# A change to a kernel

A Trainium2 kernel in raw Bass. Each change is traced through the code before it is run; then its result is given, and at the end why.

## The inputs

From the reference program:

~~~python
kernel_name = 'mk_gnn_preln_d2_gnn_r32_90ce99'
~~~

The reference program's inputs, by name, type and shape:

~~~text
x: float32 [3125, 128]
src: int32 [53125]
dst: int32 [53125]
edge_attr_64: float32 [53125, 64]
edge_weight: float32 [53125]
L0_gnn_W_lin: float32 [128, 128]
L0_gnn_b_lin: float32 [128]
L0_gnn_W_edge: float32 [64, 128]
L0_gnn_b_edge: float32 [128]
L1_gnn_W1: float32 [128, 128]
L1_gnn_b1: float32 [128]
L1_gnn_W2: float32 [128, 128]
L1_gnn_b2: float32 [128]
~~~

## The kernel

This version passes the check below. Parts that the changes do not touch are left out, as marked.

~~~python
from contextlib import ExitStack
import concourse.bass as bass
from concourse import mybir
F32 = mybir.dt.float32
BF16 = mybir.dt.bfloat16
I32 = mybir.dt.int32
ALU = mybir.AluOpType
ACT = mybir.ActivationFunctionType
P = 128
BANK = 512
def build_graph_layers(nc, x, src, dst, edge_attr, edge_weight, W_lin, b_lin, W_edge, b_edge,
                       W1, b1, W2, b2, out):
    N, D = x.shape
    E, DE = edge_attr.shape
    T = -(-N // P)
    NP = T * P
    NR = N - (T - 1) * P
    C = -(-E // P)
    ER = E - (C - 1) * P
    K = 4
    PL = C // K
    LROW = K * P
    LR = E - (PL - 1) * LROW
    DX = DE + 2
    NB = -(-NP // BANK)
# ... lines 26 to 33 stand in the diff
    UNITS = C // UNIT
    assert C % UNIT == 0 and T % 2 == 1
    table = nc.dram_tensor("node_table", [NP, D], F32, kind="Internal").ap()
    records = nc.dram_tensor("records", [T * P * TC, REC], F32, kind="Internal").ap()
    wmat = nc.dram_tensor("wmat", [NP, N], F32, kind="Internal").ap()
    with ExitStack() as ctx:
        def sb(name, shape, dt=F32):
            return ctx.enter_context(nc.sbuf_tensor(name, shape, dt))
        def sem(name):
            return ctx.enter_context(nc.semaphore(name))
        def psum(name, shape, dt=F32):
            return ctx.enter_context(nc.psum_tensor(name, shape, dt))
        x_sb = sb("x_sb", [P, T, D])
        z_sb = sb("z_sb", [P, T, D])
# ... lines 48 to 51 left out
        arena = sb("arena", [P, 4 * NP])
        rows = arena[:, :].rearrange("p (a m n) -> p a m n", a=2, m=2)
        wslot = arena[:, :].rearrange("p (k n) -> p k n", k=4)
        iota_n = arena[:, 0:NP]
# ... lines 56 to 64 stand in the diff
        last_row = sb("last_row", [P, NR])
        ohd = sb("ohd", [P, 4, P])
        ohs = sb("ohs", [P, 4, P])
        ohw = sb("ohw", [P, 4, P])
        second = sb("second", [P, 2, 2 * P + DX])
        hslot = sb("hslot", [P, 4, D])
        iotaF = sb("iotaF", [P, P])
        iotaD = sb("iotaD", [P, P])
        pcol = sb("pcol", [P, 1])
        ident = sb("ident", [P, P])
# ... lines 75 to 77 left out
        spread = sb("spread", [T, T, P], BF16)
        zeros = sb("zeros", [P, BANK])
        ones_col = sb("ones_col", [P, 1])
        listI = sb("listI", [P, 2, LROW + 1], I32)
        listF = sb("listF", [P, 3, LROW])
        scratch = sb("scratch", [P, 9 * C])
        ti = scratch[:, 0:3 * C].bitcast(I32).rearrange("p (k c) -> p k c", k=3)
        tf = scratch[:, 3 * C:9 * C].rearrange("p (k c) -> p k c", k=6)
        parts = [scratch[:, q * (NP // 2):(q + 1) * (NP // 2)].bitcast(BF16) for q in range(2)]
        parts.append(sumT[:, 0:NP // 2].bitcast(BF16))
        shiB = sb("shiB", [P, C], BF16)
        dhiB = sb("dhiB", [P, C], BF16)
        cumB = sb("cumB", [T, C], BF16)
        before = sb("before", [P, C])
        bad = sb("bad", [P, 4])
# ... lines 93 to 99 stand in the diff
        bufI = sb("bufI", [1, T], I32)
        unitF = sb("unitF", [1, T])
        unitI = sb("unitI", [1, T + 1], I32)
        flagI = sb("flagI", [1, 1], I32)
# ... lines 104 to 110 left out
        be = sb("be", [P, D])
        w1 = sb("w1", [P, D])
        w2 = sb("w2", [P, D])
        b1s = sb("b1s", [P, D])
        b2s = sb("b2s", [P, D])
        stats = sb("stats", [P, T, 6])
# ... lines 117 to 122 stand in the diff
        coef = sb("coef", [P, 2, T])
        sel = sb("sel", [P, 1])
        acc = psum("acc", [P, 8 * BANK])
        work = [acc[:, (6 + q) * BANK:(7 + q) * BANK] for q in range(2)]
# ... lines 127 to 136 stand in the diff
        hi_ready = sem("hi_ready")
        oh_src_ready = sem("oh_src_ready")
        oh_dst_ready = sem("oh_dst_ready")
        tot_done = sem("tot_done")
# ... lines 141 to 152 left out
        ln_std = sem("ln_std")
        z_ready = sem("z_ready")
# ... lines 155 to 163 left out
        stage_in = [sem(f"stage_in{k}") for k in range(NSTG)]
        scattered = [sem(f"scattered{k}") for k in range(NSTG)]
# ... lines 166 to 174 left out
        parts_ready = sem("parts_ready")
# ... lines 176 to 192 left out
        deg_sqrt = sem("deg_sqrt")
        out_done = sem("out_done")
        dve_chain = sem("dve_chain")
        fast_chain = sem("fast_chain")
# ... lines 197 to 205 stand in the diff
        EDGE_ADDS = (4, 8, 12, 16, 20)
        FROM = 3
        ADD = 1
        PIECES = 6 * 2 * 3
        def pieces_at(j):
            twos = PIECES - (TC - FROM)
            first = max(0, j - FROM) + min(max(0, j - FROM), twos)
# ... lines 213 to 233 left out
        def build_tiles(eng, body):
            for par in range(2):
                body(0, par)
            with eng.Fori(1, T // 2) as tt:
                for par in range(2):
                    body(tt, par)
            body(T // 2, 0)
# ... lines 241 to 263 stand in the diff
            sp.dma_start(we[0:DE, :], W_edge).then_inc(weights_in, 16)
            sp.dma_start(we[DE:DE + 1, :], b_lin.rearrange("(a d) -> a d", a=1)).then_inc(weights_in, 16)
# ... lines 266 to 294 stand in the diff
                        stage_load(n + 1, k)
                def next_units(first, end):
                    with sp.If(first < end):
                        with sp.Fori(first, end) as n:
                            refill(n, range(NSTG))
                def unit(t):
# ... lines 301 to 308 stand in the diff
                def tile_records(t, par):
                    first, end = unit(t), unit(t + 1)
                    with sp.If(first < end):
                        next_units(first, end - 1)
# ... lines 313 to 323 left out
                ends = [sp.value_load(tailI[0:1, q:q + 1], min_val=1, max_val=2 * NSTG) for q in range(2)]
                for n in range(2 * NSTG):
                    k = n % NSTG
                    sp.wait_ge(scattered[k], (UNITS - 1 + n // NSTG) * 16 * STG)
# ... lines 328 to 335 left out
                for r in range(2):
                    def load_weights(q, c):
                        k = slot_of(r, c)
                        sp.wait_ge(w_used, q * 4 + (c + 1 + r * T))
# ... lines 340 to 347 stand in the diff
                        sp.wait_ge(chunk_done, 2 * i + k + 1)
                        sp.dma_start(erow[:, k, 0:DE], edge_attr[bass.ds(i * (2 * P) + k * P, P), :]).then_inc(erow_in[k], 16)
                sp.wait_ge(chunk_done, C - 1)
                sp.dma_start(erow[:, 0, 0:DE], edge_attr[(C - 2) * P:(C - 1) * P, :]).then_inc(erow_in[0], 16)
                sp.wait_ge(chunk_done, C)
                sp.dma_start(erow[0:ER, 1, 0:DE], edge_attr[(C - 1) * P:E, :]).then_inc(erow_in[1], 16)
                for r in range(3):
                    sp.wait_ge(z_ready, r + 1)
                    if r:
                        sp.wait_ge(sum_done, (r + 1) * NB)
                    sp.dma_start(table.rearrange("(t p) f -> p t f", p=P), z_sb[:, :, :]).then_inc(table_out, 16)
                    sp.wait_ge(table_out, 16 * (r + 1))
            for g in range(NB):
                sp.wait_ge(rows_done, 2 * NB + g + 1)
                lo, hi = group(g)[0], group(g)[-1] + 1
                if hi == T:
                    sp.dma_start(out[(T - 1) * P:N, :], z_sb[0:NR, T - 1, :]).then_inc(out_done, 16)
                else:
                    sp.dma_start(out[lo * P:hi * P, :].rearrange("(t p) f -> p t f", p=P), z_sb[:, lo:hi, :]).then_inc(out_done, 16)
# ... lines 367 to 406 stand in the diff
                        scatter(k, c, ER if k == NSTG - 1 and c == STG - 1 else P)
            with pool.Else():
                pool.iota(iota_n, [[1, NP]], base=0, channel_multiplier=0,
                          allow_small_or_imprecise_dtypes=True).then_inc(gen_consts, 1)
                pool.memset(erow[:, :, :], 1.0).then_inc(gen_consts, 1)
                for r in range(3):
                    pool.wait_ge(table_out, 16 * (r + 1))
                    with pool.Fori(0, HALF) as i:
                        for k in range(2):
                            pool.wait_ge(idx_ready, 2 * i + k + 1 + r * C)
                            pool.wait_ge(msg_ready, 2 * i + k + 1 + r * C)
                            pool.sem_inc(pool_turn, 1)
                            pool.indirect_dma_start(
                                out=gath[:, k, :], out_offset=None, in_=table[:, :],
# ... lines 421 to 428 stand in the diff
                    act.activation(dstT[0:n, lo:hi], acc[0:n, lo:hi], ACT.Copy).then_inc(sum_copied, 1)
            fast = sorted_fits(act)
            with act.If(fast):
                def weigh(tt, u):
# ... lines 433 to 435 left out
                    act.wait_ge(ohd_ready, tt * (2 * TC) + u + 1)
                    act.activation(ohw[:, s, :], ohs[:, s, :], ACT.Copy,
                                   scale=rec[:, (u // TC) % 2, j, DE + 1:DE + 2]).then_inc(ohw_ready, 1)
                AHEAD = 2
                def take_last(t):
                    act.wait_ge(last_added, t)
                    act.activation(last_row[:, :], work[0][:, 3 * P:3 * P + NR], ACT.Copy).then_inc(last_taken, 1)
                def store_row(tt, par, q):
# ... lines 444 to 446 left out
                    act.dma_start(wmat[bass.ds(tt * (2 * P) + par * P, P), cols], rows[:, par, 1, cols]).then_inc(w_out[par], 16)
                def tile(tt, par):
                    t = tt * 2 + par
                    first = isinstance(tt, int) and tt == 0 and par == 0
                    before_ = (tt, 0) if par else (tt - 1, 1)
                    for j in range(TC):
# ... lines 453 to 463 left out
                        act.wait_ge(built, tt * (2 * TC) + (u + 5))
                        if j == 4 and not first:
                            take_last(tt * 2 + par)
                        if j == TC - 1:
                            act.activation(second[:, par, 0:2 * P], work[j % 2][:, 0:2 * P], ACT.Copy).then_inc(rec_free, 1)
                            act.activation(second[:, par, 2 * P:2 * P + DX], work[j % 2][:, 2 * P:2 * P + DX],
                                           ACT.Copy).then_inc(evac, 1)
                            continue
                        n = nodes_of(j)
# ... lines 473 to 478 stand in the diff
                build_tiles(act, tile)
                for q in range(STORES):
                    store_row(T // 2, 0, q)
# ... lines 482 to 484 left out
                for g, (lo, hi) in enumerate(banks):
                    if g < NB - 1:
                        act.activation(sumT[:, lo:hi], acc[:, lo:hi], ACT.Copy).then_inc(sum_copied, 1)
                    act.wait_ge(edge_t, g + 1)
                    act.activation(edgeT[0:DX, lo:hi], work[g % 2][0:DX, 0:hi - lo], ACT.Copy).then_inc(sum_copied, 1)
                    if g == 1:
                        act.wait_ge(w_out[0], 16 * STORES * (T // 2 + 1))
                        act.sem_inc(w_stored, 1)
                act.wait_ge(sum_copied, 2 * NB - 1)
                act.sem_inc(sum_copied, 1)
# ... lines 495 to 500 left out
            act.activation(std[:, :], std[:, :], ACT.Sqrt).then_inc(ln_std, 1)
            for r in range(2):
                with act.If(fast):
                    def scale_rows(q, c):
                        k, t = slot_of(r, c), q * 4 + c
                        act.wait_ge(w_used, t + (1 + r * T))
                        if r == 0:
                            act.activation(hslot[:, k, :], row_of(x_sb, t), ACT.Relu, bias=coef[:, 1, bass.ds(t, 1)],
                                           scale=coef[:, 0, bass.ds(t, 1)]).then_inc(h_ready, 1)
                        else:
                            act.wait_ge(rows_done, q + (NB + c // 4 + 1))
                            act.activation(hslot[:, k, :], row_of(z_sb, t), ACT.Relu,
                                           scale=dinv[:, bass.ds(t, 1)]).then_inc(h_ready, 1)
                    def row_of(a, t):
                        return a[:, bass.ds(t, 1), :].rearrange("p a f -> p (a f)")
                    if r == 0:
                        act.wait_ge(coef_ready, 1)
                    weight_tiles(act, scale_rows)
# ... lines 519 to 532 stand in the diff
                mm = pe.matmul(tot, pick[:, T - 1 - j:2 * T - 1 - j], oh_src[:, j, :], start=(j == 0), stop=(j == T - 1))
            mm.then_inc(tot_done, 1)
            pe.wait_ge(cum_ready, 1)
            for j in range(T):
                if j >= 4:
                    pe.wait_ge(rank_taken, j - 3)
                o = acc[:, (j % 4) * BANK:(j % 4) * BANK + C]
                pe.matmul(o, triB[:, :], oh_src[:, j, :], start=True, stop=False)
                pe.matmul(o, spread[:, j, :], cumB[:, :], start=False, stop=True).then_inc(rank_done, 1)
# ... lines 542 to 552 stand in the diff
            for g in range(G):
                mm = pe.matmul(acc[0:T, 4 * BANK:4 * BANK + T], ident[0:G * T, g * T:(g + 1) * T],
                               cnt[0:G * T, g * T:(g + 1) * T], start=(g == 0), stop=(g == G - 1))
            mm.then_inc(count_done, 1)
# ... lines 557 to 560 left out
            pe.matmul(acc[0:1, 6 * BANK + 64:6 * BANK + 65], bad[:, 2:3], ones_col[:, :], start=True, stop=True).then_inc(bad_done, 1)
# ... lines 562 to 565 left out
            def chunk_sums(r):
                n = DX if r == 0 else P
                clear_sums(n, banks)
                with pe.Fori(0, HALF) as i:
                    for k in range(2):
# ... lines 571 to 578 left out
                        for lo, hi in banks:
                            mm = pe.matmul(acc[0:n, lo:hi], lhs, onehot[:, k, lo:hi], start=False, stop=False,
                                           skip_group_check=True)
                        mm.then_inc(chunk_done, 1)
                if r >= 2:
                    for t in range(T):
                        mm = pe.matmul(acc[:, t * P:(t + 1) * P], z_sb[:, t, :], ident[:, :], start=False,
                                       stop=False, skip_group_check=True)
                else:
                    mm = pe.matmul(acc[0:n, NP - P:NP], zeros[:, 0:n], zeros[:, 0:P], start=False, stop=False,
                                   skip_group_check=True)
                mm.then_inc(sum_done, 1)
                pe.wait_ge(sum_done, r * NB + 1)
                pe.sem_inc(sum_done, NB - 1)
            def project(r, g):
                for t in group(g):
                    cols = slice(t * P, (t + 1) * P)
                    mm = pe.matmul(acc[:, cols], sumT[:, cols], (wl, w1, w2)[r][:, :], start=True, stop=(r > 0))
                    if r == 0:
                        mm = pe.matmul(acc[:, cols], edgeT[0:DX, cols], we[0:DX, :], start=False, stop=True)
                mm.then_inc(proj_done, 1)
            fast = sorted_fits(pe)
            with pe.If(fast):
                pe.sem_inc(built, 4)
                pe.sem_inc(row_summed, 2)
                clear_sums(P, banks[:6])
                pe.wait_ge(parts_ready, 1)
# ... lines 606 to 612 left out
                def sum_row_last(t, par):
                    for q in range(3):
                        mm = pe.matmul(work[0][:, 3 * P:3 * P + NR], parts[q][:, bass.ds(t * P, P)],
# ... lines 616 to 618 left out
                def chunk(tt, par, j):
# ... lines 620 to 628 left out
                    for n in pieces[:1]:
                        mm = sum_row(tt * 2 + (par - 1), 1 - par, n)
# ... lines 631 to 660 left out
                def turn_edges(g):
                    if g >= 2:
                        pe.wait_ge(sum_copied, 2 * g - 2)
                    for t in group(g):
                        mm = pe.transpose(work[g % 2][0:DX, (t % 4) * P:(t % 4 + 1) * P], edge_acc[:, t, :], ident[:, :])
# ... lines 666 to 674 left out
            with pe.Else():
# ... lines 676 to 679 left out
                for t in range(T):
                    mm = pe.matmul(acc[:, 7 * BANK + t:7 * BANK + t + 1], edgeT[0:DX, t * P:(t + 1) * P], sel[0:DX, :],
                                   start=True, stop=True)
                mm.then_inc(deg_done, 1)
# ... lines 684 to 687 left out
            for r in range(1, 3):
                with pe.If(fast):
                    def weigh_tile(q, c):
# ... lines 691 to 694 left out
                        for b, (lo, hi) in enumerate(banks):
                            hi = min(hi, N)
                            first = isinstance(q, int) and t == 0
                            if first:
                                pe.wait_ge(rows_done, (r - 1) * NB + b + 1)
                            mm = pe.matmul(acc[:, lo:hi], hslot[:, k, :], wslot[:, k, lo:hi], start=first,
                                           stop=False, skip_group_check=True)
                            if isinstance(q, int) and t == T - 1:
                                mm.then_inc(sum_done, 1)
                        if not (isinstance(q, int) and t == T - 1):
                            mm.then_inc(w_used, 1)
                        else:
                            pe.wait_ge(sum_done, (r + 2) * NB)
                            pe.sem_inc(w_used, 1)
                    weight_tiles(pe, weigh_tile)
                with pe.Else():
                    pe.wait_ge(rows_done, r * NB)
                    pe.wait_ge(z_ready, r + 1)
# ... lines 713 to 717 left out
        def _(dve):
            def chained(done):
                count = [0]
                def link(ins):
                    count[0] += 1
                    ins.then_inc(done, 1)
                    dve.wait_ge(done, count[0])
                return link
            link, link_fast, link_general = chained(dve_chain), chained(fast_chain), chained(general_chain)
            def wide(col):
                return col.unsqueeze(2).broadcast_to([P, T, D])
# ... lines 729 to 754 stand in the diff
            dve.tensor_copy(shiB[:, :], ti[:, 2, :])
            dve.tensor_copy(dhiB[:, :], listI[:, 0, 0:C])
            dve.tensor_copy(tf[:, S_HI, :], ti[:, 2, :]).then_inc(hi_ready, 1)
            dve.tensor_copy(tf[:, D_HI, :], listI[:, 0, 0:C]).then_inc(hi_ready, 1)
            dve.wait_ge(hi_ready, 2)
            for j in range(T):
                dve.tensor_scalar(oh_src[:, j, :], shiB[:, :], float(j), None, ALU.is_equal).then_inc(oh_src_ready, 1)
            dve.wait_ge(pool_consts, 6)
            dve.tensor_scalar(ti[:, 0, :], ti[:, 0, :], P - 1, None, ALU.bitwise_and)
            dve.tensor_scalar(ti[:, 1, :], ti[:, 1, :], P - 1, None, ALU.bitwise_and)
            dve.tensor_tensor(tf[:, D_LO, :], tf[:, S_HI, :], tf[:, D_HI, :], ALU.is_equal)
            dve.tensor_scalar(tf[:, WR, :], tf[:, S_HI, :], -1.0 / P, T / P, ALU.mult, ALU.add)
            link(dve.scalar_tensor_tensor(out=tf[:, S_HI, :], in0=tf[:, D_HI, :], scalar=float(P * TC), in1=tf[:, S_HI, :],
                                          op0=ALU.mult, op1=ALU.add))
# ... lines 769 to 775 stand in the diff
            link(last)
            tot = acc[0:T, 7 * BANK:7 * BANK + C]
            dve.wait_ge(tot_done, 1)
            link(dve.tensor_copy(tf[0:T, POS, :], tot))
# ... lines 780 to 784 left out
            dve.tensor_copy(cumB[:, :], ti[0:T, 2, :]).then_inc(cum_ready, 1)
            for j in range(T):
                dve.wait_ge(rank_done, j + 1)
                if j >= 2:
                    dve.wait_ge(rank_taken, j - 1)
# ... lines 790 to 798 stand in the diff
            dve.tensor_scalar(listI[:, 0, 0:C], ti[:, 2, :], P - 1, None, ALU.bitwise_and)
            link(dve.tensor_scalar(listI[:, 1, 0:C], ti[:, 2, :], P, None, ALU.bitwise_and))
            dve.tensor_copy(tf[:, WR, :], listI[:, 0, 0:C])
            link(dve.tensor_copy(tf[:, POS, :], listI[:, 1, 0:C]))
            link(dve.scalar_tensor_tensor(out=tf[:, S_HI, :], in0=tf[:, WR, :], scalar=float(TC), in1=tf[:, S_HI, :],
# ... lines 804 to 815 stand in the diff
            dve.tensor_reduce(rowsum[:, :], acc[0:T, 4 * BANK:4 * BANK + T], mybir.AxisListType.X, ALU.add).then_inc(rowsum_ready, 1)
            link(dve.scalar_tensor_tensor(out=cnt[0:T, 0:T], in0=ident[0:T, 0:T], scalar=-float(P),
                                          in1=acc[0:T, 4 * BANK:4 * BANK + T], op0=ALU.mult, op1=ALU.add))
            link(dve.tensor_reduce(bad[0:T, 1:2], cnt[0:T, 0:T], mybir.AxisListType.X, ALU.max))
            link(dve.tensor_scalar(bad[0:T, 1:2], bad[0:T, 1:2], -float(P), 0.0, ALU.add, ALU.max))
            link(dve.tensor_tensor(bad[:, 2:3], bad[:, 0:1], bad[:, 1:2], ALU.add))
            dve.wait_ge(cum_done, 1)
            ends = acc[0:1, 6 * BANK:6 * BANK + T]
# ... lines 824 to 834 stand in the diff
                                          op0=ALU.mult, op1=ALU.add))
            dve.tensor_scalar(heldI[:, :], heldI[:, :], NSTG, 1, ALU.add, ALU.max)
            link(dve.tensor_scalar(unitF[:, 0:1], unitI[:, T - 3:T - 2], float(UNITS - 2), None, ALU.is_gt))
            link(dve.tensor_tensor(bad[0:1, 2:3], bad[0:1, 2:3], unitF[:, 0:1], ALU.add))
# ... lines 839 to 857 stand in the diff
                dve.tensor_copy(slotF[:, k, :], metaP[:, :, bass.ds(2 * i + k, 1)].rearrange("p f a -> p (f a)")).then_inc(ew_ready, 1)
            def one_hot(k):
                dve.tensor_scalar(onehot[:, k, :], iota_n, slotF[:, k, 0:1], None, ALU.is_equal).then_inc(oh_ready, 1)
            def weigh_rows(r):
                with dve.Fori(0, HALF) as i:
                    for k in range(2):
# ... lines 864 to 866 left out
                        dve.tensor_copy(slotI[:, k, :], metaP[:, 1, bass.ds(2 * i + k, 1)]).then_inc(idx_ready, 1)
# ... lines 868 to 870 left out
                        dve.tensor_scalar(msg[:, k, :], gath[:, k, :], ones_col[:, :] if r == 0 else slotF[:, k, 2:3],
                                          None, ALU.mult).then_inc(msg_ready, 1)
            fast = sorted_fits(dve)
# ... lines 874 to 885 stand in the diff
                    par, j, s = (u // TC) % 2, u % TC, u % 4
                    r = rec[:, par, j, :]
                    if j == 0:
                        dve.wait_ge(rec_in[par], tt * 16 + (16 + 16 * (u // (2 * TC))))
                    dve.wait_ge(built, tt * (2 * TC) + (u + 1))
                    dve.tensor_scalar(ohd[:, s, :], iotaD[:, :], r[:, DE + 3:DE + 4], None, ALU.is_equal)
                    ins = dve.tensor_scalar(ohs[:, s, :], iotaF[:, :], r[:, DE + 2:DE + 3], None, ALU.is_equal)
                    if j in WEIGHED:
                        ins = dve.tensor_scalar(ohw[:, s, :], iotaF[:, :], r[:, DE + 2:DE + 3], r[:, DE + 1:DE + 2],
                                                ALU.is_equal, ALU.mult)
                    ins.then_inc(ohd_ready, 1)
                AHEAD = 3
                def tile(tt, par):
                    t = tt * 2 + par
                    for j in range(TC):
                        u = par * TC + j
                        first = isinstance(tt, int) and tt == 0 and par == 0
# ... lines 903 to 910 left out
                def add_second(t, par):
                    dve.wait_ge(evac, t * TC + TC)
                    at = rows[:, par, :, bass.ds(t * P, P)]
                    dve.tensor_tensor(at, at, second[:, par, 0:2 * P].rearrange("p (m n) -> p m n", m=2),
                                      ALU.add).then_inc(row_ready, 1)
                    at = edge_acc[:, bass.ds(t, 1), :].rearrange("p a f -> p (a f)")
                    dve.wait_ge(edge_added, t + 2)
                    dve.tensor_tensor(at, at, second[:, par, 2 * P:2 * P + DX], ALU.add).then_inc(second_added, 1)
                def add_edges(t, par, q):
# ... lines 920 to 922 left out
                    ins = dve.tensor_tensor(edge_acc[:, part, :], edge_acc[:, part, :], edge_row[:, par, part, :], ALU.add)
                    if q == len(EDGE_ADDS) - 1:
                        ins.then_inc(edge_added, 1)
                def add_last(t):
                    dve.wait_ge(last_taken, t + 1)
                    dve.tensor_tensor(sumT[:, 6 * BANK:N], sumT[:, 6 * BANK:N], last_row[:, :],
                                      ALU.add).then_inc(last_added, 1)
# ... lines 930 to 938 left out
            with dve.Else():
                dve.sem_inc(chunk_done, 2)
# ... lines 941 to 1025 left out
~~~

## The check

Each version is built for the chip and then run in the instruction-level simulator with its race detector on. The run must end, and the outputs must be finite and agree with the reference within bounds. A version can fail by a data race, a semaphore race, a deadlock, NaN or inf, wrong values, a read of memory that it has not written, or a refusal by the build. The simulator fills memory that was never written with NaN and refuses most reads of bytes that still belong to an earlier tile. The race detector takes semaphore waits and drains, with what follows from them, as order. Queue order serves between TensorE's matmuls and transposes, except in the row-tile case below; on another engine it does not order a compute instruction's write after an earlier compute instruction's read, whatever the distance. It also counts as data races, when nothing orders them, two engines on one PSUM bank and 32-partition quadrant, reads included; two matmuls from different row tiles of one tiling mode into one bank and quadrant; and two Pool instructions in which different Q7 cores both read or both write the same 16 partitions, the cores being counted from each operand's start partition. A wait on an engine's compute instruction covers its earlier compute instructions. Most reads of SBUF or PSUM bytes last written under another tensor's name are refused, padding included.

## Change 1, to the kernel above

~~~diff
--- before.py
+++ after.py
@@ -26,8 +26,10 @@
     EPS = 1e-5
     assert C % K == 0 and PL <= P and D == P and DX <= P
     TC = T + 1
-    MX = 6
-    REC = DE + MX
+    MX = 5
+    REC = DE + 4
+    ROW = DE + MX
+    LEAD = (PL - 1) // 16 * 16
     STG = 4
     NSTG = 4
     UNIT = STG * NSTG
@@ -56,9 +58,9 @@
         onehot = arena[:, NP:3 * NP].rearrange("p (k n) -> p k n", k=2)
         arena_b = arena[:, :].bitcast(BF16)
         oh_src = arena_b[:, 0:T * C].rearrange("p (j c) -> p j c", j=T)
-        oh_dst = arena_b[:, T * C:2 * T * C]
+        oh_dst = arena_b[:, T * C:2 * T * C].rearrange("p (j c) -> p j c", j=T)
         rec = sb("rec", [P, 2, TC, REC])
-        stage = sb("stage", [P, NSTG, STG, REC])
+        stage = sb("stage", [P, NSTG, STG, ROW])
         metaX = sb("metaX", [P, C, MX])
         metaP = sb("metaP", [P, 3, C])
         edge_acc = sb("edge_acc", [P, T, DX])
@@ -93,7 +95,6 @@
         cnt = sb("cnt", [P, 5 * T])
         rowsum = sb("rowsum", [T, 1])
         upto = sb("upto", [T, T])
-        wholeI = sb("wholeI", [1, 1], I32)
         heldI = sb("heldI", [1, T], I32)
         tailI = sb("tailI", [1, 2], I32)
         bufF = sb("bufF", [1, T])
@@ -117,6 +118,7 @@
         mv = sb("mv", [P, T, 2])
         std = sb("std", [P, T])
         rstd = sb("rstd", [P, T])
+        shift = sb("shift", [P, T])
         deg = sb("deg", [P, T])
         degpos = sb("degpos", [P, T])
         dinv = sb("dinv", [P, T])
@@ -127,10 +129,22 @@
         x_in = sem("x_in")
         lists_in = sem("lists_in")
         weights_in = sem("weights_in")
+        next_in = sem("next_in")
+        edge_w_in = sem("edge_w_in")
+        list_pads = sem("list_pads")
+        rec_zero = sem("rec_zero")
         pads_set = sem("pads_set")
+        pos_ready = sem("pos_ready")
+        meta_kept = sem("meta_kept")
+        edge_w_t = sem("edge_w_t")
+        first_part = sem("first_part")
+        rest_ready = sem("rest_ready")
+        second_part = sem("second_part")
+        ln_shift = sem("ln_shift")
+        ident_set = sem("ident_set")
         pool_consts = sem("pool_consts")
         consts = sem("consts")
-        zeros_out = [sem(f"zeros_out{k}") for k in range(2)]
+        zeros_out = sem("zeros_out")
         bias_sum = sem("bias_sum")
         lists_f = sem("lists_f")
         lists_t = sem("lists_t")
@@ -197,9 +211,8 @@
         general_chain = sem("general_chain")
         pool_turn = sem("pool_turn")
         HALF = C // 2
-        ZT = T // 2 + 1
         FIRST = 1
-        ZL = T - 1 - FIRST * NSTG
+        PIECE = 5
         WEIGHED = range(2, TC, 3)
         BY_ACT = TC - len(WEIGHED)
         STORES = 4
@@ -241,23 +254,21 @@
         @block.sync
         def _(sp):
             full = (PL - 1) * LROW
-            sp.wait_ge(pads_set, 3)
-            for f, a in ((1, dst), (0, src)):
-                sp.dma_start(listI[0:PL - 1, f, 0:LROW], a[0:full].rearrange("(p n) -> p n", n=LROW)).then_inc(lists_in, 16)
-                sp.dma_start(listI[PL - 1:PL, f, 0:LR], a[full:E].rearrange("(p n) -> p n", p=1)).then_inc(lists_in, 16)
+            def load_rows(to, a, done):
+                sp.dma_start(to[0:LEAD, 0:LROW], a[0:LEAD * LROW].rearrange("(p n) -> p n", n=LROW)).then_inc(done, 16)
+                sp.dma_start(to[LEAD:PL - 1, 0:LROW],
+                             a[LEAD * LROW:full].rearrange("(p n) -> p n", n=LROW)).then_inc(done, 16)
+                sp.dma_start(to[PL - 1:PL, 0:LR], a[full:E].rearrange("(p n) -> p n", p=1)).then_inc(done, 16)
+            sp.wait_ge(list_pads, 3)
+            load_rows(listI[:, 0, :], src, lists_in)
+            load_rows(listI[:, 1, :], dst, lists_in)
+            load_rows(listF[:, 2, :], edge_weight, edge_w_in)
             sp.dma_start(listI[0:PL - 1, 1, LROW:LROW + 1],
                          dst[LROW:full + 1:LROW].rearrange("(p n) -> p n", n=1),
-                         allow_slow_non_contiguous=True).then_inc(lists_in, 16)
-            sp.dma_start(listF[0:PL - 1, 2, :], edge_weight[0:full].rearrange("(p n) -> p n", n=LROW)).then_inc(lists_in, 16)
-            sp.dma_start(listF[PL - 1:PL, 2, 0:LR], edge_weight[full:E].rearrange("(p n) -> p n", p=1)).then_inc(lists_in, 16)
+                         allow_slow_non_contiguous=True).then_inc(next_in, 16)
             sp.dma_start(x_sb[:, 0:T - 1, :], x[0:(T - 1) * P, :].rearrange("(t p) f -> p t f", p=P)).then_inc(x_in, 16)
-            sp.wait_ge(pads_set, 6)
+            sp.wait_ge(pads_set, 2)
             sp.dma_start(x_sb[0:NR, T - 1, :], x[(T - 1) * P:N, :]).then_inc(x_in, 16)
-            def zero_records(first, end):
-                for t in range(first, end):
-                    sp.dma_start(records[t * P * TC:(t + 1) * P * TC, :].rearrange("(p j) r -> p j r", p=P),
-                                 rec[:, 1, :, :]).then_inc(zeros_out[t >= ZT], 16)
-            zero_records(0, ZL)
             sp.dma_start(wl[:, :], W_lin).then_inc(weights_in, 16)
             sp.dma_start(w1[:, :], W1).then_inc(weights_in, 16)
             sp.dma_start(w2[:, :], W2).then_inc(weights_in, 16)
@@ -266,29 +277,34 @@
             sp.dma_start(be[DE:DE + 1, :], b_edge.rearrange("(a d) -> a d", a=1)).then_inc(weights_in, 16)
             sp.dma_start(b1s[:, :], b1.rearrange("(a d) -> a d", a=1).broadcast_to([P, D])).then_inc(weights_in, 16)
             sp.dma_start(b2s[:, :], b2.rearrange("(a d) -> a d", a=1).broadcast_to([P, D])).then_inc(weights_in, 16)
+            def stage_edges(unit, k):
+                row = unit * (UNIT * P) + k * (STG * P)
+                sp.dma_start(stage[:, k, :, 0:DE],
+                             edge_attr[bass.ds(row, STG * P), :].rearrange("(c p) f -> p c f", p=P)).then_inc(stage_in[k], 16)
+            def stage_meta(unit, k):
+                sp.dma_start(stage[:, k, :, DE:ROW],
+                             metaX[:, bass.ds(unit * UNIT + k * STG, STG), :]).then_inc(stage_in[k], 16)
+            for k in range(NSTG):
+                stage_edges(0, k)
+            sp.wait_ge(pos_ready, 1)
+            for k in range(NSTG):
+                stage_meta(0, k)
+            for n in range(FIRST):
+                for k in range(NSTG):
+                    sp.wait_ge(scattered[k], (n + 1) * 16 * STG)
+                    stage_edges(n + 1, k)
+                    stage_meta(n + 1, k)
             fast = sorted_fits(sp)
             with sp.If(fast):
                 def stage_load(unit, k, last=False):
-                    row = unit * (UNIT * P) + k * (STG * P)
                     if last:
                         at = (C - STG) * P
                         sp.dma_start(stage[:, k, 0:STG - 1, 0:DE],
                                      edge_attr[at:(C - 1) * P, :].rearrange("(c p) f -> p c f", p=P)).then_inc(stage_in[k], 16)
                         sp.dma_start(stage[0:ER, k, STG - 1, 0:DE], edge_attr[(C - 1) * P:E, :]).then_inc(stage_in[k], 16)
                     else:
-                        sp.dma_start(stage[:, k, :, 0:DE],
-                                     edge_attr[bass.ds(row, STG * P), :].rearrange("(c p) f -> p c f", p=P)).then_inc(stage_in[k], 16)
-                    sp.dma_start(stage[:, k, :, DE:REC],
-                                 metaX[:, bass.ds(unit * UNIT + k * STG, STG), :]).then_inc(stage_in[k], 16)
-                for k in range(NSTG):
-                    stage_load(0, k)
-                zero_records(ZL, ZL + 1)
-                for n in range(FIRST):
-                    for k in range(NSTG):
-                        sp.wait_ge(scattered[k], (n + 1) * 16 * STG)
-                        stage_load(n + 1, k)
-                        z = ZL + 1 + n * NSTG + k
-                        zero_records(z, z + 1)
+                        stage_edges(unit, k)
+                    stage_meta(unit, k)
                 def refill(n, ks):
                     for k in ks:
                         sp.wait_ge(scattered[k], n * (16 * STG) + 16 * STG)
@@ -301,8 +317,7 @@
                     return sp.value_load(unitI[0:1, bass.ds(t, 1)], min_val=0, max_val=UNITS - 2)
                 def load_records(t, par):
                     if par:
-                        for z, n in zip(zeros_out, (ZT, T - ZT)):
-                            sp.wait_ge(z, 16 * n)
+                        sp.wait_ge(zeros_out, 16 * T)
                     sp.wait_ge(rec_free, t + 1)
                     at = records[bass.ds(t * (P * TC), P * TC), :].rearrange("(p j) r -> p j r", p=P)
                     sp.dma_start(rec[:, par, :, :], at).then_inc(rec_in[par], 16)
@@ -340,8 +355,9 @@
                         sp.dma_start(wslot[:, k, 0:N], wmat[bass.ds(q * (4 * P) + c * P, P), :]).then_inc(w_in[k], 16)
                     weight_tiles(sp, load_weights)
             with sp.Else():
-                for z, n in zip(zeros_out, (ZT, ZL - ZT)):
-                    sp.wait_ge(z, 16 * n)
+                sp.wait_ge(zeros_out, 16 * T)
+                for k in range(NSTG):
+                    sp.wait_ge(stage_in[k], 32 * (FIRST + 1))
                 sp.wait_ge(gen_consts, 2)
                 with sp.Fori(0, HALF - 1) as i:
                     for k in range(2):
@@ -367,40 +383,39 @@
             sp.wait_ge(out_done, 16 * NB)
         @block.gpsimd
         def _(pool):
-            pool.memset(listI[:, 0, :], -1).then_inc(pads_set, 1)
-            pool.memset(listI[:, 1, :], N - 1).then_inc(pads_set, 1)
-            pool.memset(listF[:, 2, :], 0.0).then_inc(pads_set, 1)
+            tail = LEAD // 32 * 32
+            pool.memset(listI[tail:P, 0, LR:LROW + 1], -1).then_inc(list_pads, 1)
+            pool.memset(listI[tail:P, 1, LR:LROW + 1], N - 1).then_inc(list_pads, 1)
+            pool.memset(listF[tail:P, 2, LR:LROW], 0.0).then_inc(list_pads, 1)
             pool.iota(iotaF[:, :], [[1, P]], base=0, channel_multiplier=0,
                       allow_small_or_imprecise_dtypes=True).then_inc(pool_consts, 1)
             pool.iota(pcol[:, :], [[0, 1]], base=0, channel_multiplier=1,
                       allow_small_or_imprecise_dtypes=True).then_inc(pool_consts, 1)
-            pool.memset(rec[:, 1, :, :], 0.0).then_inc(pads_set, 1)
+            pool.memset(rec[:, 1, :, :], 0.0).then_inc(rec_zero, 1)
             pool.memset(x_sb[:, T - 1, :], 0.0).then_inc(pads_set, 1)
             pool.memset(we[:, :], 0.0).then_inc(pads_set, 1)
+            pool.memset(ones_col[:, :], 1.0).then_inc(pool_consts, 1)
             pool.memset(zeros[:, :], 0.0).then_inc(pool_consts, 1)
-            pool.memset(ones_col[:, :], 1.0).then_inc(pool_consts, 1)
-            pool.memset(metaX[:, :, :], 1.0).then_inc(pool_consts, 1)
+            pool.memset(metaX[:, :, 0], 1.0).then_inc(pool_consts, 1)
             pool.memset(edge_acc[:, :, :], 0.0).then_inc(pool_consts, 1)
+            def scatter(k, c, n=P):
+                pool.indirect_dma_start(
+                    out=records[:, :], out_offset=bass.IndirectOffsetOnAxis(
+                        ap=stage[0:n, k, c, REC:ROW].bitcast(I32), axis=0),
+                    in_=stage[0:n, k, c, 0:REC], in_offset=None).then_inc(scattered[k], 16)
+            pool.wait_ge(zeros_out, 16 * T)
+            for k in range(NSTG):
+                pool.wait_ge(stage_in[k], 32)
+                for c in range(STG):
+                    scatter(k, c)
             fast = sorted_fits(pool)
             with pool.If(fast):
-                def scatter(k, c, n=P):
-                    pool.indirect_dma_start(
-                        out=records[:, :], out_offset=bass.IndirectOffsetOnAxis(
-                            ap=stage[0:n, k, c, DE + 4:DE + 5].bitcast(I32), axis=0),
-                        in_=stage[0:n, k, c, :], in_offset=None).then_inc(scattered[k], 16)
-                def scatter_units(first, end):
-                    with pool.Fori(first, end) as n:
-                        for k in range(NSTG):
-                            pool.wait_ge(stage_in[k], n * 32 + 32)
-                            pool.sem_inc(pool_turn, 1)
-                            for c in range(STG):
-                                scatter(k, c)
-                pool.wait_ge(zeros_out[0], 16 * ZT)
-                early = pool.value_load(wholeI[0:1, 0:1], min_val=0, max_val=UNITS - 2)
-                with pool.If(0 < early):
-                    scatter_units(0, early)
-                pool.wait_ge(zeros_out[1], 16 * (T - ZT))
-                scatter_units(early, UNITS - 1)
+                with pool.Fori(1, UNITS - 1) as n:
+                    for k in range(NSTG):
+                        pool.wait_ge(stage_in[k], n * 32 + 32)
+                        pool.sem_inc(pool_turn, 1)
+                        for c in range(STG):
+                            scatter(k, c)
                 for k in range(NSTG):
                     pool.wait_ge(stage_in[k], UNITS * 32 + (16 if k == NSTG - 1 else 0))
                     for c in range(STG):
@@ -421,8 +436,26 @@
                                 in_offset=bass.IndirectOffsetOnAxis(ap=slotI[:, k, :], axis=0)).then_inc(gath_in[k], 16)
         @block.scalar
         def _(act):
+            act.wait_ge(rec_zero, 1)
+            for t in range(T):
+                act.dma_start(records[t * P * TC:(t + 1) * P * TC, :].rearrange("(p j) r -> p j r", p=P),
+                              rec[:, 1, :, :]).then_inc(zeros_out, 16)
+            def keep_list(f):
+                act.activation(metaP[:, f, :].rearrange("p (l k) -> p l k", k=K),
+                               acc[:, (4 + f) * BANK:(4 + f) * BANK + K * PL].rearrange("p (k l) -> p l k", k=K), ACT.Copy)
+            act.wait_ge(lists_t, 1)
+            for f in range(2):
+                keep_list(f)
+            act.wait_ge(edge_w_t, 1)
+            act.activation(metaP[:, 2, :].rearrange("p (l k) -> p l k", k=K),
+                           acc[:, 6 * BANK:6 * BANK + K * PL].rearrange("p (k l) -> p l k", k=K),
+                           ACT.Copy).then_inc(meta_kept, 1)
             act.wait_ge(ln_var, 1)
             act.activation(std[:, :], std[:, :], ACT.Sqrt).then_inc(ln_std, 1)
+            act.wait_ge(ln_shift, 1)
+            for t in range(T):
+                ins = act.activation(z_sb[:, t, :], x_sb[:, t, :], ACT.Relu, bias=shift[:, t:t + 1], scale=rstd[:, t:t + 1])
+            ins.then_inc(z_ready, 1)
             def copy_sums(r, dstT, n):
                 for b, (lo, hi) in enumerate(banks):
                     act.wait_ge(sum_done, r * NB + b + 1)
@@ -473,6 +506,15 @@
                         act.activation(rows[:, par, :, j * P:j * P + n],
                                        work[j % 2][:, 0:2 * P].rearrange("p (m n) -> p m n", m=2)[:, :, 0:n], ACT.Copy)
                         act.activation(edge_row[:, par, j, :], work[j % 2][:, 2 * P:2 * P + DX], ACT.Copy).then_inc(evac, 1)
+                rows_z = z_sb[:, :, :].rearrange("p t f -> p (t f)")
+                act.wait_ge(z_ready, 1)
+                for q in range(PIECE):
+                    at = slice(q * NP // PIECE, (q + 1) * NP // PIECE)
+                    act.activation(parts[0][:, at], rows_z[:, at], ACT.Copy).then_inc(first_part, 1)
+                for q in range(PIECE):
+                    at = slice(q * NP // PIECE, (q + 1) * NP // PIECE)
+                    act.wait_ge(rest_ready, q + 1)
+                    act.activation(parts[1][:, at], rows_z[:, at], ACT.Copy).then_inc(second_part, 1)
                 act.sem_inc(rec_free, 2)
                 for u in range(AHEAD):
                     weigh(0, u)
@@ -519,14 +561,19 @@
                 copy_sums(2 + r, sumT, P)
         @block.tensor
         def _(pe):
+            def turn_list(f):
+                for k in range(K):
+                    mm = pe.transpose(acc[:, (4 + f) * BANK + k * PL:(4 + f) * BANK + (k + 1) * PL],
+                                      listF[0:PL, f, k * P:(k + 1) * P], ident[0:PL, 0:PL])
+                return mm
+            pe.wait_ge(ident_set, 1)
+            pe.wait_ge(lists_f, 2)
+            turn_list(0)
+            turn_list(1).then_inc(lists_t, 1)
+            pe.wait_ge(edge_w_in, 16 * 3)
+            turn_list(2).then_inc(edge_w_t, 1)
             pe.wait_ge(consts, 1)
             pe.wait_ge(pool_consts, 6)
-            pe.wait_ge(lists_f, 2)
-            for f in range(3):
-                for k in range(K):
-                    mm = pe.transpose(acc[:, f * BANK + k * PL:f * BANK + (k + 1) * PL],
-                                      listF[0:PL, f, k * P:(k + 1) * P], ident[0:PL, 0:PL])
-            mm.then_inc(lists_t, 1)
             tot = acc[0:T, 7 * BANK:7 * BANK + C]
             for j in range(T):
                 pe.wait_ge(oh_src_ready, j + 1)
@@ -542,11 +589,13 @@
             G = 5
             pairs = acc[0:G * T, 5 * BANK:5 * BANK + G * T].rearrange("p (c j) -> p c j", c=G)
             src_by_chunk = oh_src.rearrange("p j c -> p c j")
+            dst_by_chunk = oh_dst.rearrange("p j c -> p c j")
             pe.wait_ge(oh_dst_ready, 1)
+            pe.wait_ge(meta_kept, 1)
             for q in range(C // G):
-                pe.matmul(pairs, oh_dst[:, q * (G * T):(q + 1) * (G * T)], src_by_chunk[:, q * G:(q + 1) * G, :],
+                pe.matmul(pairs, dst_by_chunk[:, q * G:(q + 1) * G, :], src_by_chunk[:, q * G:(q + 1) * G, :],
                           start=(q == 0), stop=False, skip_group_check=True)
-            mm = pe.matmul(pairs[0:T, 0, :], oh_dst[:, (C - 1) * T:C * T], src_by_chunk[:, C - 1, :],
+            mm = pe.matmul(pairs[0:T, 0, :], dst_by_chunk[:, C - 1, :], src_by_chunk[:, C - 1, :],
                            start=False, stop=True, skip_group_check=True)
             mm.then_inc(pairs_done, 1)
             pe.wait_ge(pairs_copied, 1)
@@ -729,26 +778,23 @@
             def variances():
                 dve.tensor_scalar(std[:, :], mv[:, :, 1], EPS, None, ALU.add).then_inc(ln_var, 1)
             dve.wait_ge(pool_consts, 2)
-            dve.tensor_scalar(ident[:, :], iotaF[:, :], pcol[:, :], None, ALU.is_equal)
+            dve.tensor_scalar(ident[:, :], iotaF[:, :], pcol[:, :], None, ALU.is_equal).then_inc(ident_set, 1)
             dve.tensor_scalar(identB[:, :], iotaF[:, :], pcol[:, :], None, ALU.is_equal)
             dve.tensor_scalar(triB[:, :], iotaF[:, :], pcol[:, :], None, ALU.is_gt)
             dve.tensor_scalar(pick[:, :], iotaF[:, 0:2 * T - 1], float(T - 1), None, ALU.is_equal)
-            dve.tensor_scalar(spread[:, :, :], iotaF[0:T, 0:T].unsqueeze(2).broadcast_to([T, T, P]), pcol[0:T, :], None,
-                              ALU.is_equal)
             dve.tensor_scalar(upto[:, :], iotaF[0:T, 0:T], pcol[0:T, :], None, ALU.is_ge)
             dve.tensor_scalar(sel[:, :], pcol[:, :], float(DE + 1), None, ALU.is_equal)
-            dve.tensor_scalar(iotaD[:, :], iotaF[:, :], 1.0, None, ALU.add).then_inc(consts, 1)
-            dve.wait_ge(lists_in, 16 * 7)
+            dve.tensor_scalar(iotaD[:, :], iotaF[:, :], 1.0, None, ALU.add)
+            dve.wait_ge(lists_in, 16 * 6)
             for f in range(2):
                 dve.tensor_copy(listF[:, f, :], listI[:, f, 0:LROW]).then_inc(lists_f, 1)
+            dve.tensor_scalar(spread[:, :, :], iotaF[0:T, 0:T].unsqueeze(2).broadcast_to([T, T, P]), pcol[0:T, :], None,
+                              ALU.is_equal).then_inc(consts, 1)
             dve.wait_ge(lists_t, 1)
-            for f in range(3):
-                last = dve.tensor_copy(metaP[:, f, :].rearrange("p (l k) -> p l k", k=K),
-                                       acc[:, f * BANK:f * BANK + K * PL].rearrange("p (k l) -> p l k", k=K))
-            link(last)
             S_HI, D_HI, WR, POS, S_LO, D_LO = range(6)
             for f in range(2):
-                last = dve.tensor_copy(ti[:, f, :], metaP[:, f, :])
+                last = dve.tensor_copy(ti[:, f, :].rearrange("p (l k) -> p l k", k=K),
+                                       acc[:, (4 + f) * BANK:(4 + f) * BANK + K * PL].rearrange("p (k l) -> p l k", k=K))
             link(last)
             dve.tensor_scalar(ti[:, 2, :], ti[:, 0, :], 7, None, ALU.arith_shift_right)
             link(dve.tensor_scalar(listI[:, 0, 0:C], ti[:, 1, :], 7, None, ALU.arith_shift_right))
@@ -769,7 +815,9 @@
             dve.tensor_tensor(tf[:, D_LO, :], tf[:, D_LO, :], tf[:, WR, :], ALU.mult)
             dve.tensor_scalar(metaX[:, :, 3], ti[:, 1, :], 1.0, None, ALU.add)
             dve.tensor_copy(metaX[:, :, 2], ti[:, 0, :])
-            link(dve.tensor_copy(metaX[:, :, 1], metaP[:, 2, :]))
+            dve.wait_ge(edge_w_t, 1)
+            link(dve.tensor_copy(metaX[:, :, 1].rearrange("p (l k) -> p l k", k=K),
+                                 acc[:, 6 * BANK:6 * BANK + K * PL].rearrange("p (k l) -> p l k", k=K)))
             earlier = [before[:, :], tf[:, S_LO, :]]
             for e in earlier:
                 last = dve.memset(e, 0.0)
@@ -790,9 +838,6 @@
                 last = dve.copy_predicated(earlier[j % 2], oh_src[:, j, :].bitcast(mybir.dt.uint16),
                                            acc[:, (j % 4) * BANK:(j % 4) * BANK + C])
                 last.then_inc(rank_taken, 1)
-                last = dve.tensor_scalar(oh_dst.rearrange("p (c t) -> p c t", t=T)[:, :, j], dhiB[:, :], float(j), None,
-                                         ALU.is_equal)
-            last.then_inc(oh_dst_ready, 1)
             dve.wait_ge(rank_taken, T)
             link(dve.tensor_tensor(before[:, :], before[:, :], tf[:, S_LO, :], ALU.add))
             link(dve.tensor_copy(ti[:, 2, :], before[:, :]))
@@ -804,12 +849,28 @@
                                           op0=ALU.mult, op1=ALU.add))
             link(dve.tensor_tensor(tf[:, POS, :], tf[:, POS, :], tf[:, D_LO, :], ALU.mult))
             link(dve.tensor_tensor(tf[:, POS, :], tf[:, POS, :], tf[:, S_HI, :], ALU.add))
-            link(dve.tensor_copy(metaX[:, :, 4].bitcast(I32), tf[:, POS, :]))
+            dve.tensor_copy(metaX[:, :, 4].bitcast(I32), tf[:, POS, :]).then_inc(pos_ready, 1)
+            for j in range(T):
+                last = dve.tensor_scalar(oh_dst[:, j, :], dhiB[:, :], float(j), None, ALU.is_equal)
+            last.then_inc(oh_dst_ready, 1)
             G = 5
             link(dve.memset(bad[:, :], 0.0))
             link(dve.tensor_tensor(listF[0:PL, 0, 0:LROW - 1], listF[0:PL, 1, 0:LROW - 1], listF[0:PL, 1, 1:LROW], ALU.is_gt))
             link(dve.tensor_reduce(bad[0:PL, 0:1], listF[0:PL, 0, 0:LROW - 1], mybir.AxisListType.X, ALU.add))
+            dve.wait_ge(next_in, 16)
             link(dve.tensor_tensor(bad[0:PL - 1, 3:4], listF[0:PL - 1, 1, LROW - 1:LROW], listI[0:PL - 1, 1, LROW:LROW + 1], ALU.is_gt))
+            dve.wait_ge(x_in, 32)
+            for t in range(T):
+                last = dve.bn_stats(stats[:, t, :], x_sb[:, t, :])
+            link(last)
+            for t in range(T):
+                last = dve.bn_aggr(mv[:, t, :], stats[:, t, :])
+            link(last)
+            variances()
+            dve.wait_ge(ln_std, 1)
+            link(dve.reciprocal(rstd[:, :], std[:, :]))
+            dve.scalar_tensor_tensor(out=shift[:, :], in0=mv[:, :, 0], scalar=-1.0, in1=rstd[:, :],
+                                     op0=ALU.mult, op1=ALU.mult).then_inc(ln_shift, 1)
             dve.wait_ge(pairs_done, 1)
             dve.tensor_copy(cnt[0:G * T, :], acc[0:G * T, 5 * BANK:5 * BANK + G * T]).then_inc(pairs_copied, 1)
             dve.wait_ge(count_done, 1)
@@ -824,11 +885,9 @@
             link(dve.memset(unitI[:, :], FIRST))
             dve.tensor_scalar(unitF[:, :], ends, float(UNIT * P - 1), float((FIRST + 2) * UNIT * P - 1), ALU.add, ALU.max)
             link(dve.tensor_scalar(bufF[:, :], ends, float(STG * P - 1), None, ALU.add))
-            dve.tensor_copy(wholeI[:, :], ends[:, ZT - 1:ZT])
             dve.tensor_copy(unitI[:, 1:T + 1], unitF[:, :])
             link(dve.tensor_copy(bufI[:, :], bufF[:, :]))
             dve.tensor_scalar(unitI[:, 1:T + 1], unitI[:, 1:T + 1], (UNIT * P).bit_length() - 1, None, ALU.arith_shift_right)
-            dve.tensor_scalar(wholeI[:, :], wholeI[:, :], (UNIT * P).bit_length() - 1, None, ALU.arith_shift_right)
             link(dve.tensor_scalar(bufI[:, :], bufI[:, :], (STG * P).bit_length() - 1, None, ALU.arith_shift_right))
             dve.tensor_scalar(tailI[:, :], bufI[:, T - 3:T - 1], -(UNITS - 2) * NSTG, 1, ALU.add, ALU.max)
             link(dve.scalar_tensor_tensor(out=heldI[:, :], in0=unitI[:, 1:T + 1], scalar=-float(NSTG), in1=bufI[:, :],
@@ -839,19 +898,6 @@
             dve.tensor_tensor(bad[:, 2:3], bad[:, 2:3], bad[:, 3:4], ALU.add).then_inc(bad_ready, 1)
             dve.wait_ge(bad_done, 1)
             dve.tensor_scalar(flagI[:, :], acc[0:1, 6 * BANK + 64:6 * BANK + 65], 0.0, None, ALU.is_equal).then_inc(flag_ready, 1)
-            dve.wait_ge(x_in, 32)
-            for t in range(T):
-                last = dve.bn_stats(stats[:, t, :], x_sb[:, t, :])
-            link(last)
-            for t in range(T):
-                last = dve.bn_aggr(mv[:, t, :], stats[:, t, :])
-            link(last)
-            variances()
-            dve.wait_ge(ln_std, 1)
-            link(dve.reciprocal(rstd[:, :], std[:, :]))
-            link(dve.tensor_tensor(z_sb[:, :, :], x_sb[:, :, :], wide(mv[:, :, 0]), ALU.subtract))
-            link(dve.tensor_tensor(z_sb[:, :, :], z_sb[:, :, :], wide(rstd[:, :]), ALU.mult))
-            dve.tensor_scalar(z_sb[:, :, :], z_sb[:, :, :], 0.0, None, ALU.max).then_inc(z_ready, 1)
             dve.wait_ge(weights_in, 16 * 8)
             dve.tensor_tensor(we[DE:DE + 1, :], we[DE:DE + 1, :], be[DE:DE + 1, :], ALU.add).then_inc(bias_sum, 1)
             def take_slots(n, i, k):
@@ -874,12 +920,16 @@
             with dve.If(fast):
                 dve.memset(sumT[:, 6 * BANK:NP], 0.0)
                 dve.memset(wslot[:, :, N:NP], 0.0)
-                dve.wait_ge(z_ready, 1)
                 rowsF = z_sb[:, :, :].rearrange("p t f -> p (t f)")
-                for q in range(2):
-                    link_fast(dve.tensor_copy(parts[q], rowsF))
-                    link_fast(dve.tensor_tensor(rowsF, rowsF, parts[q], ALU.subtract))
-                dve.tensor_copy(parts[2], rowsF).then_inc(parts_ready, 1)
+                for q in range(PIECE):
+                    at = slice(q * NP // PIECE, (q + 1) * NP // PIECE)
+                    dve.wait_ge(first_part, q + 1)
+                    dve.tensor_tensor(rowsF[:, at], rowsF[:, at], parts[0][:, at], ALU.subtract).then_inc(rest_ready, 1)
+                for q in range(PIECE):
+                    at = slice(q * NP // PIECE, (q + 1) * NP // PIECE)
+                    dve.wait_ge(second_part, q + 1)
+                    last = dve.tensor_tensor(parts[2][:, at], rowsF[:, at], parts[1][:, at], ALU.subtract)
+                last.then_inc(parts_ready, 1)
                 dve.sem_inc(edge_added, 2)
                 dve.sem_inc(last_added, 1)
                 def one_hots(tt, u):
~~~

### Trace

1. The hunks, in the diff's order.
- Sizes: MX 6→5, REC = DE+4, ROW = DE+5, LEAD. `oh_dst` becomes j-major, `stage` is ROW wide, `shift` is new and `wholeI` is gone.
- Semaphores: next_in, edge_w_in, list_pads, rec_zero, pos_ready, meta_kept, edge_w_t, first_part, rest_ready, second_part, ln_shift and ident_set are new. zeros_out becomes one semaphore.
- SP: list loads are split at LEAD. Units 0 and 1 are staged before the flag.
- Pool: pads become partial, unit 0 is scattered before the flag, and the `early` split is gone.
- ACT: it issues the record zeroing, copies metaP out of PSUM banks 4, 5 and 6, forms z_sb, and makes parts 0 and 1.
- PE: list transposes move from banks 0..2 to 4..6 and split over lists_t and edge_w_t. The pair matmuls take j-major weights.
- DVE: ti and metaX column 1 are read straight from PSUM. oh_dst, the statistics and the parts work move.

2. Sizes. `sumT[:, 6 * BANK:N]`, G*T ≤ 128 and odd T give T = 25, NP = 3200, NB = 7. C is a multiple of 16, C mod 5 = 1 (one remainder chunk), C ≤ 512, and 9C ≥ 3200 for `parts`. So C is 416 or 496, PL is 104 or 124, and LROW is 512. One list's transposes fill K*PL = 416 or 496 columns, which is one bank. LEAD is 96 or 112, and `tail` is 96, a quadrant start.

3. Do the partial pads leave needed bytes unwritten? The memsets cover `listI[tail:P, f, LR:LROW + 1]` and the DMAs cover rows 0..PL-1. Rows PL..127, columns 0..LR-1, are written by nobody shown before the list copies. Yet `dve.tensor_copy(listF[:, f, :], listI[:, f, 0:LROW])` covers 128 rows. The values are int32, so the conversion need not give NaN, and the transposes take only `listF[0:PL, ...]`. The garbage reaches no shown consumer. It is still a read of unwritten bytes, so it stays as a secondary risk.

4. Are pads and loads ordered? SP waits `list_pads, 3` before any list DMA. lists_in collects 2 × 3 DMAs × 16 = 96, matching `16 * 6`. edge_w_in collects 48, matching `16 * 3`. The column-512 DMA has its own next_in, waited before the only shown read. DVE rewrites columns 0..C-1 only, away from column 512. These are closed by their waits.

5. Transposes. PE waits `ident_set, 1` and `lists_f, 2`, writes bank 4 (src) and bank 5 (dst), and increments lists_t to 1. It then waits edge_w_in, writes bank 6 and increments edge_w_t. All outputs span partitions 0..127, hence four quadrants.

6. Who reads banks 4 and 5, and in what order? ACT has `act.wait_ge(lists_t, 1)`, then `keep_list(0)` reading `acc[:, 4*BANK : 4*BANK+K*PL]` and `keep_list(1)` reading bank 5. DVE has `dve.wait_ge(lists_t, 1)`, then `tensor_copy(ti[:, 0, :]..., acc[:, 4*BANK...])` and the same for bank 5.
Both are released by the same increment. ACT's only earlier work is its rec_zero wait and the zeroing DMA issues. DVE's is the listF copies and `spread`.

7. Could another semaphore order those reads? ACT's next signal is `meta_kept`, after bank 6, and its shown waiter is PE before `pairs`. DVE's next is its chain link, then hi_ready, and ACT waits on neither before keep_list. ACT's second wait, edge_w_t, comes from PE, which by then has waited only on ident_set, lists_f and edge_w_in, all before DVE's reads.
So neither engine's reads of bank 4 or bank 5 follow the other's. The Trainium skill's PSUM page says two engines on one bank and quadrant collide even as two reads, and that colliding reads can return wrong data. The check counts reads too. This is a data race on banks 4 and 5.

8. Bank 6 is a second instance of the pattern. ACT's metaP[:, 2] copy and DVE's `metaX[:, :, 1]` copy both read it after `edge_w_t, 1`. DVE gets there later, after the list arithmetic, but no wait on meta_kept stands before it. Distance in time is not order, so this pair is unordered as well.

9. PE against those readers. `tot` uses bank 7 and the rank matmuls use banks 0..3. `pairs` overwrites bank 5 after `oh_dst_ready` (DVE past its read) and `meta_kept` (ACT past its reads). Counting writes bank 4 after pairs_copied. PE is ordered, which leaves only the ACT–DVE pairs of steps 6 and 8.

10. Scatter path. pool_consts still totals 6: iotaF, pcol, ones_col, zeros, metaX, edge_acc. metaX column 0 comes from Pool, and DVE waited for 6 before pos_ready, so all five columns precede `stage_meta`. Pool waits zeros_out 400 = 16*25 and stage_in[k] ≥ 32 (one edge DMA plus one meta DMA). SP refills unit 1 after scattered[k] ≥ 64. Pool's loop from n = 1 waits 64. Offsets come from column REC = DE+4, which is meta column 4, the int32 position. Else waits `32 * (FIRST + 1)` = 64, matching. No deadlock shows here.

11. Layer norm. DVE runs `variances()` and waits ln_std. ACT reaches that Sqrt after edge_w_t, which does not depend on DVE's later work. ln_shift covers the earlier rstd. ACT writes z_sb and raises z_ready. There is no cycle. The formula relu(x·rstd − mean·rstd) equals the old one.

12. Parts. There are 5 pieces of 640 columns. ACT writes parts[0], DVE subtracts after first_part q+1, ACT reads the remainder after rest_ready q+1, and DVE makes parts[2] after second_part q+1. Each hand-off has a wait. The scratch bytes were last used by DVE before its flag work; sorted_fits' own wait is left out.

13. `oh_dst` as a strided stationary operand: `dst_by_chunk[:, q*G:(q+1)*G, :]` is partition plus two free dims, 125 columns, in bf16. The moving operand already had that shape. The c-major order matches `pairs`' rows, so values keep their meaning. The Trainium skill does not forbid such a stationary pattern, so a build refusal is only a small residue.

14. Ranking. The unordered ACT and DVE reads of banks 4 and 5 exist on every schedule, early in the kernel, before the flag. The detector should meet them first. The unwritten listI rows come slightly earlier; this trace ranks them second. The forecast is a data race through a PSUM bank conflict.

Verdict before the run: it fails with a data race (chance of passing: 9 in 100).

### Result

The version was refused by the build.

~~~text
AssertionError: matmul: the stationary operand (lhsT) lowers to [[25600, 128], [1, 5], [416, 25]], which must be a [K, M] pattern with exactly one free dimension (got 3 dims including the partition dim); slice or rearrange lhsT so its free dims merge (the compiler back end: "RHS AP can only have one free dimension")
  line 1073, in kernel: build_graph_layers(nc, *args, out)
  line 562, in build_graph_layers: @block.tensor
  line 596, in _: pe.matmul(pairs, dst_by_chunk[:, q * G:(q + 1) * G, :], src_by_chunk[:, q * G:(q + 1) * G, :],
~~~

## Trying a fix

The build names line 596: lhsT lowers to [1, 5] and [416, 25], yet may have one free dimension. The new j-major `oh_dst`, with C = 416, sets chunks 1 apart and nodes 416 apart, so five chunks of 25 cannot merge; step 13 took this for small. Chunk-major storage makes those 125 columns contiguous, still in the change's later loop.

The refusal hid three more faults. ACT and DVE reads of banks 4 to 6 are unordered (steps 6, 8); `dve_chain` and `meta_kept` can order them. Pads starting at partition 96 use Q7 cores 0 and 1 where `iotaF` uses cores 6 and 7, with no wait between. The list copies read the unwritten rows of step 3; 0:PL suffices.

~~~diff
--- before.py
+++ after.py
@@ -59,5 +59,5 @@
         arena_b = arena[:, :].bitcast(BF16)
         oh_src = arena_b[:, 0:T * C].rearrange("p (j c) -> p j c", j=T)
-        oh_dst = arena_b[:, T * C:2 * T * C].rearrange("p (j c) -> p j c", j=T)
+        oh_dst = arena_b[:, T * C:2 * T * C]
         rec = sb("rec", [P, 2, TC, REC])
         stage = sb("stage", [P, NSTG, STG, ROW])
@@ -388,4 +388,5 @@
             pool.memset(listI[tail:P, 1, LR:LROW + 1], N - 1).then_inc(list_pads, 1)
             pool.memset(listF[tail:P, 2, LR:LROW], 0.0).then_inc(list_pads, 1)
+            pool.wait_ge(list_pads, 3)
             pool.iota(iotaF[:, :], [[1, P]], base=0, channel_multiplier=0,
                       allow_small_or_imprecise_dtypes=True).then_inc(pool_consts, 1)
@@ -445,4 +446,5 @@
                                acc[:, (4 + f) * BANK:(4 + f) * BANK + K * PL].rearrange("p (k l) -> p l k", k=K), ACT.Copy)
             act.wait_ge(lists_t, 1)
+            act.wait_ge(dve_chain, 1)
             for f in range(2):
                 keep_list(f)
@@ -590,11 +592,10 @@
             pairs = acc[0:G * T, 5 * BANK:5 * BANK + G * T].rearrange("p (c j) -> p c j", c=G)
             src_by_chunk = oh_src.rearrange("p j c -> p c j")
-            dst_by_chunk = oh_dst.rearrange("p j c -> p c j")
             pe.wait_ge(oh_dst_ready, 1)
             pe.wait_ge(meta_kept, 1)
             for q in range(C // G):
-                pe.matmul(pairs, dst_by_chunk[:, q * G:(q + 1) * G, :], src_by_chunk[:, q * G:(q + 1) * G, :],
+                pe.matmul(pairs, oh_dst[:, q * (G * T):(q + 1) * (G * T)], src_by_chunk[:, q * G:(q + 1) * G, :],
                           start=(q == 0), stop=False, skip_group_check=True)
-            mm = pe.matmul(pairs[0:T, 0, :], dst_by_chunk[:, C - 1, :], src_by_chunk[:, C - 1, :],
+            mm = pe.matmul(pairs[0:T, 0, :], oh_dst[:, (C - 1) * T:C * T], src_by_chunk[:, C - 1, :],
                            start=False, stop=True, skip_group_check=True)
             mm.then_inc(pairs_done, 1)
@@ -788,5 +789,5 @@
             dve.wait_ge(lists_in, 16 * 6)
             for f in range(2):
-                dve.tensor_copy(listF[:, f, :], listI[:, f, 0:LROW]).then_inc(lists_f, 1)
+                dve.tensor_copy(listF[0:PL, f, :], listI[0:PL, f, 0:LROW]).then_inc(lists_f, 1)
             dve.tensor_scalar(spread[:, :, :], iotaF[0:T, 0:T].unsqueeze(2).broadcast_to([T, T, P]), pcol[0:T, :], None,
                               ALU.is_equal).then_inc(consts, 1)
@@ -816,5 +817,5 @@
             dve.tensor_scalar(metaX[:, :, 3], ti[:, 1, :], 1.0, None, ALU.add)
             dve.tensor_copy(metaX[:, :, 2], ti[:, 0, :])
-            dve.wait_ge(edge_w_t, 1)
+            dve.wait_ge(meta_kept, 1)
             link(dve.tensor_copy(metaX[:, :, 1].rearrange("p (l k) -> p l k", k=K),
                                  acc[:, 6 * BANK:6 * BANK + K * PL].rearrange("p (k l) -> p l k", k=K)))
@@ -852,5 +853,6 @@
             dve.tensor_copy(metaX[:, :, 4].bitcast(I32), tf[:, POS, :]).then_inc(pos_ready, 1)
             for j in range(T):
-                last = dve.tensor_scalar(oh_dst[:, j, :], dhiB[:, :], float(j), None, ALU.is_equal)
+                last = dve.tensor_scalar(oh_dst.rearrange("p (c t) -> p c t", t=T)[:, :, j], dhiB[:, :], float(j), None,
+                                         ALU.is_equal)
             last.then_inc(oh_dst_ready, 1)
             G = 5
~~~

The flat slices are those of the passing kernel. The first `link` follows the `ti` copies, so `dve_chain` at 1 covers both reads; its later increments follow DVE's own wait. `meta_kept` follows ACT's bank 6 read, and ACT by then needs nothing later from DVE, so no cycle forms. The Pool wait counts its own three memsets. Risks are the DVE block, not yet reached by the build, and left-out users of the moved buffers. Chance of passing: 72 in 100.

The patched version passed the check.

The pass confirms the flat operand: the build accepts it and the values agree; it was not run on a chip. Since all edits ran together, it does not prove that the ACT and DVE waits, the Pool wait or the `0:PL` copy were each needed. The patch cures the refusal: `lhsT` again has one free dimension. It gives up the contiguous `oh_dst` write and ACT's list reads beside DVE's. In "nodes 416 apart", the index counts tiles of 128 nodes.

## Why change 1 failed

The rule comes from the message: a stationary operand has one free dimension. Two dimensions with counts above one merge only where the outer step equals the inner step times the inner count, which chunk-major storage satisfies and tile-major storage does not. Before the change, DVE's strided write into a flat `oh_dst` protected these matmuls: the stride stood on the write, and PE took one contiguous run.

On a chip. The build refuses this version, so no program exists and nothing reaches a chip.

The trace in hindsight. Step 13 described the operand correctly as "partition plus two free dims, 125 columns", then leaned on the moving operand's shape and called a refusal "only a small residue". The form of one proves nothing for the other. The removed lines were the printed hint: they kept `oh_dst` flat for PE, while `src_by_chunk` stayed strided.

Step 14 ranked a run-time fault ahead of a build check, which comes first. Step 6 also understated DVE's earlier work, which includes `ident` and other constants. Step 7 put `edge_w_in` before DVE's reads, but it counts SP's loads, which no wait orders with those reads; its conclusion does not change. Step 4 asked only whether pads and loads are ordered, and did not count the Q7 cores of the memsets that start at partition 96 against the `iota` after them.

The unordered reads of banks 4, 5 and 6 (steps 6 to 8), the Pool cores and the unwritten `listI` rows of step 3 were never run in the failing version.

To carry over. When a change re-lays out a matmul's stationary operand, write its steps and counts and check that the free dimensions merge into one; a legal moving operand of the same form does not settle it.
